# A change to a kernel

A Trainium2 kernel in raw Bass. Each change is traced through the code before it is run; then its result is given, and at the end why.

## The inputs

From the reference program:

~~~python
kernel_name = 'mk_perceiver_d1_seqx_r4_5c6122'
~~~

The reference program's inputs, by name, type and shape:

~~~text
x: float32 [8, 64, 256]
ctx_1024: float32 [8, 1601, 256]
L0_xattn_Wq: float32 [256, 256]
L0_xattn_bq: float32 [256]
L0_xattn_Wk: float32 [256, 256]
L0_xattn_bk: float32 [256]
L0_xattn_Wv: float32 [256, 256]
L0_xattn_bv: float32 [256]
L0_xattn_Wo: float32 [256, 256]
L0_xattn_bo: float32 [256]
L0_attn_key: float32 [4, 512, 256]
L0_attn_value: float32 [4, 512, 256]
L0_attn_in_proj_weight: float32 [768, 256]
L0_attn_out_proj_weight: float32 [256, 256]
L0_ffn_Wg: float32 [256, 8]
L0_ffn_bg: float32 [8]
L0_ffn_W1: float32 [8, 256, 1024]
L0_ffn_b1: float32 [8, 1024]
L0_ffn_W2: float32 [8, 1024, 256]
L0_ffn_b2: float32 [8, 256]
~~~

## The kernel

This version passes the check below. Parts that the changes do not touch are left out, as marked.

~~~python
from contextlib import ExitStack
import concourse.bass as bass
from concourse import mybir
F32 = mybir.dt.float32
F32R = mybir.dt.float32r
BF16 = mybir.dt.bfloat16
ACT = mybir.ActivationFunctionType
ALU = mybir.AluOpType
AX = mybir.AxisListType
P = 128
B, Q, D = 8, 64, 256
S = 1601
H, DK = 16, 16
DC = D // P
HG = P // DK
G = H // HG
PAIRS = HG // 2
TOK = B * Q
TT = TOK // P
KT = -(-S // P)
ROWS = [min(P, S - P * k) for k in range(KT)]
CW = 402
CH = [0, 400, 800, S - CW]
NC = len(CH)
EDGE = [0] + [c + CW for c in CH]
ROW_TILES = 2
RT = P // ROW_TILES
RH = HG // ROW_TILES
E, HID = 8, 1024
HC = HID // P
EPS = 1e-5
# ... lines 32 to 39 stand in the diff
PIECES = 4
PIECE = DC * HID // PIECES
K_AT = {k: [k] for k in range(K_UNITS)}
V_AT = {3: [0, 1]} | {k: [k - 2] for k in range(4, KT)}
def in_order(counts):
    return {k: range(sum(n for j, n in counts.items() if j < k), sum(n for j, n in counts.items() if j <= k))
            for k in counts}
# ... lines 47 to 57 stand in the diff
LAST_V_AT = 1
CHAIN_AT = {3: ["y1"], 5: ["xt1"], 6: ["qk", "v"], 8: ["s0"], 10: ["st00", "st01"], 12: ["s1"], 13: ["st10", "st11"],
            15: ["o0"], 16: ["o1"], 18: ["y2"], 20: ["xt2"], 21: ["router"], 24: ["gt"], 25: ["b2"]}
CHAIN_AT_LAST = {2: ["y1"], 4: ["xt1"], 5: ["qk", "v"], 7: ["s0"], 8: ["st00", "st01"], 10: ["s1"],
                 11: ["st10", "st11"], 12: ["o0", "o1"], 14: ["y2"], 16: ["xt2"], 17: ["router"], 19: ["gt"],
# ... lines 63 to 70 left out
SECOND_HI_AT, SECOND_LO_AT = 4, 7
EXP_FROM, EXP_TO = 5, 7
LAST_ROWS_AT = 13
# ... lines 74 to 80 stand in the diff
        self.banks = banks
        self.chain = chain
        self.after_shift = after_shift
        self.before = before
        self.at = {}
# ... lines 86 to 95 left out
    def counts(self, n):
        a = sum(self.by_act[:n])
        return n, a, n - a
    def bank_of(self, n):
        return self.banks[n % len(self.banks)]
    def total(self):
        return self.counts(len(self.by_act))
    def wait_filled(self, eng, sem, n):
        eng.wait_ge(sem, self.before[0] + n + 1)
    def wait_read_act(self, eng, by_act, kind):
        n = next(n for s in range(STEPS) for n, k, _ in self.at[s] if k == kind)
        eng.wait_ge(by_act, self.before[1] + self.counts(n + 1)[1])
    def wait_shift(self, eng, by_act, bi):
        if bi == 0:
            eng.wait_ge(by_act, self.before[1] - self.after_shift)
# ... lines 111 to 119 left out
    def wait_free(self, eng, by_act, by_dve, n):
# ... lines 121 to 127 left out
        if self.by_act[n - ring]:
            eng.wait_ge(by_act, self.before[1] + a)
        else:
            eng.wait_ge(by_dve, self.before[2] + d)
def alternate(a, b):
    row = []
    while a or b:
        row += a[:1] + b[:1]
        a, b = a[1:], b[1:]
    return row
def step_units(k, own, following, chain):
# ... lines 139 to 141 left out
    others = [("K", u) for u in K_AT.get(k, [])] if following else []
    others += [(c, 0) for c in chain]
    row = m + others
# ... lines 145 to 148 left out
def unit_of_max(u):
# ... lines 150 to 152 left out
    width = EDGE[c + 1] - EDGE[c]
    return c, g, r * (PAIRS // ROW_TILES) + i, width + width % 2
def add(a, b, times=1):
    return tuple(x + times * y for x, y in zip(a, b))
# ... lines 157 to 172 stand in the diff
        return Units(add(start, middle_total, t - 1), 2, CHAIN_AT)
    last = Units(add(start, middle_total, TT - 2), 1, CHAIN_AT_LAST)
    tail = Units(add(last.before, last.total()), 0, CHAIN_ALONE, False, banks=ALONE_BANKS)
    return prologue, first, middle, last, tail
PROLOGUE, FIRST, MIDDLE, LAST, TAIL = runs()
def perceiver_kernel(nc, x, ctx_t, w_t, wg_t, biases, bo_row, bg_row, w1, b1, w2, b2, eye, masks, causal, out):
    stack = ExitStack()
    with stack:
        def sem(name):
            return stack.enter_context(nc.semaphore(name))
        def sb(name, shape, dt=F32, where=stack):
            return where.enter_context(nc.sbuf_tensor(name, shape, dt))
        ident = sb("ident", [P, P])
        ones_bf = sb("ones_bf", [P, P], BF16)
        ident_bf = sb("ident_bf", [P, P], BF16)
        ones_f = sb("ones_f", [P, P])
        zero = sb("zero", [P, 1])
        neg_half = sb("neg_half", [P, TT])
# ... lines 191 to 194 left out
        bias_sb = sb("bias_sb", [P, 3, DC])
# ... lines 196 to 201 left out
        x_all = sb("x_all", [P, TT, D])
# ... lines 203 to 205 left out
        w_sb = sb("w_sb", [P, 6, DC, D])
# ... lines 207 to 210 left out
        mean_var = sb("mean_var", [P, TT, 2])
        var_eps = sb("var_eps", [P, TT])
        rstd = sb("rstd", [P, TT])
        x1 = sb("x1", [P, D])
        xn = sb("xn", [P, D])
        xn_t = sb("xn_t", [P, DC, P])
# ... lines 217 to 233 left out
        earlier = sb("earlier", [P, E, E])
        gate_tile = sb("gate_tile", [P, E])
        gates_t = sb("gates_t", [E, P])
        attn = ExitStack()
        with attn:
            wk_hi = sb("wk_hi", [P, DC, D], F32R, attn)
            wk_lo = sb("wk_lo", [P, DC, D], F32R, attn)
            wv_hi = sb("wv_hi", [P, DC, D], F32R, attn)
            wv_lo = sb("wv_lo", [P, DC, D], F32R, attn)
            q_hi = sb("q_hi", [P, B, G, Q], F32R, attn)
            q_lo = sb("q_lo", [P, B, G, Q], F32R, attn)
# ... lines 245 to 253 left out
            prob_sum = sb("prob_sum", [P, G * 512], F32, attn)
            qbd_hi = sb("qbd_hi", [P, 2, G, RH, Q], F32R, attn)
            qbd_lo = sb("qbd_lo", [P, 2, G, RH, Q], F32R, attn)
            maxes = sb("maxes", [P, G * PAIRS, NC], F32, attn)
            neg_max = sb("neg_max", [P, G * PAIRS], F32, attn)
# ... lines 259 to 266 stand in the diff
            w_hi_0 = sb("w_hi_0", [P, 2, DC * HID], F32R, moe)
            w_lo_0 = sb("w_lo_0", [P, 2, DC * HID], F32R, moe)
            raw_1 = sb("raw_1", [P, 2, DC * HID], F32, moe)
            h_raw = sb("h_raw", [P, 2, TOK], F32, moe)
            h_hi = sb("h_hi", [P, 4, TOK], F32R, moe)
# ... lines 272 to 275 left out
            w_hi = [w_hi_0, sb("w_hi_1", [P, 2, DC * HID], F32R, moe)]
            w_lo = [w_lo_0, sb("w_lo_1", [P, 2, DC * HID], F32R, moe)]
        bank = stack.enter_context(nc.psum_tensor("bank", [P, 8, 512], F32))
# ... lines 279 to 285 stand in the diff
        consts_made = sem("consts_made")
        exponent_made = sem("exponent_made")
        kv_weights_split = sem("kv_weights_split")
        stats_ready = sem("stats_ready")
        rstd_ready = sem("rstd_ready")
        xn_ready = sem("xn_ready")
        xt_psum = sem("xt_psum")
        xt_ready = sem("xt_ready")
        q_psum = sem("q_psum")
        q_hi_done = sem("q_hi_done")
        q_split = sem("q_split")
        bo_psum = sem("bo_psum")
# ... lines 298 to 300 left out
        filled = sem("filled")
        read_act = sem("read_act")
        read_dve = sem("read_dve")
# ... lines 304 to 313 left out
        xn1_ready = sem("xn1_ready")
# ... lines 315 to 317 left out
        xn2_ready = sem("xn2_ready")
# ... lines 319 to 335 left out
        def is_first(b):
            return isinstance(b, int) and b == 0
        def sum_probabilities(engine, eng, b, k, s, pieces):
# ... lines 339 to 344 left out
            for i in range(pieces):
                cols = slice(i * G * 512 // pieces, (i + 1) * G * 512 // pieces)
                acc = prob_sum[0:ROWS[k], cols] if k else zero[:, 0:1].broadcast_to([P, G * 512 // pieces])
                ins = engine.tensor_tensor(prob_sum[0:ROWS[k], cols], probs[0:ROWS[k], s % 2, cols], acc[0:ROWS[k]],
                                           ALU.add)
# ... lines 350 to 356 stand in the diff
                sp.dma_start(ctx_raw[:, c % 2, :, 0:EDGE[c + 1] - EDGE[c]],
                             ctx_t[b, :, :, EDGE[c]:EDGE[c + 1]]).then_inc(ctx_in[c % 2], 16)
# ... lines 359 to 374 stand in the diff
                for bi in range(2):
                    for c in range(NC):
                        load(2 * t + bi, c)
            sp.wait_ge(scores_done, (B - 1) * KT + LAST_V_AT + 2)
            load_expert(0, 0)
            load_expert(1, 1)
            with sp.Fori(1, E // 2) as p:
                for i in range(2):
                    sp.wait_ge(w_split, (2 * p + i - 1) * 2 * PIECES)
                    load_expert(2 * p + i, i)
            sp.wait_ge(y_taken, E)
            sp.dma_start(out, x_all[:, :, :]).then_inc(stored, 16)
            sp.wait_ge(stored, 16)
        @block.gpsimd
        def _(pool):
            nc.gpsimd.memset(zero[:, :], 0.0).then_inc(consts_made, 1)
            nc.gpsimd.memset(neg_half[:, :], -0.5).then_inc(exponent_made, 1)
            nc.gpsimd.memset(ones_bf[:, :], 1.0).then_inc(consts_made, 1)
# ... lines 393 to 405 stand in the diff
                for s in range(STEPS):
                    bi, k = divmod(s, KT)
# ... lines 408 to 430 stand in the diff
                units.wait_filled(act, filled, n)
                if kind == "K":
                    c, g = divmod(u, G)
                    nc.scalar.activation(k_hi[parity][:, g, EDGE[c]:EDGE[c + 1]], src[:, EDGE[c] - CH[c]:CW],
                                         ACT.Identity, bias=bias_sb[:, 1, g:g + 1]).then_inc(k_hi_done, 1)
                elif kind in ("V", "VL"):
                    nc.scalar.activation(v_sb[0:ROWS[u], u * D:u * D + D], src[0:ROWS[u], 0:D],
                                         ACT.Copy).then_inc(read_act, 1)
# ... lines 439 to 445 stand in the diff
                    nc.scalar.activation(k2_t[:, :, :], src[:, G * P:2 * G * P].rearrange("p (g n) -> p g n", g=G),
                                         ACT.Copy)
                    nc.scalar.activation(q2_t[:, :, :], src[:, 0:G * P].rearrange("p (g n) -> p g n", g=G),
                                         ACT.Copy, scale=SCALE).then_inc(read_act, 1)
                elif kind == "v":
                    nc.scalar.activation(v2[:, :], src[:, 0:D], ACT.Copy).then_inc(read_act, 1)
                elif kind.startswith("st"):
                    bi, g = int(kind[2]), int(kind[3])
                    rows = slice(bi * Q, bi * Q + Q)
                    nc.scalar.activation(probs2[rows, g * 512:g * 512 + 512], src[rows, :], ACT.Exp)\
                        .then_inc(read_act, 1)
                elif kind == "xt2":
                    nc.scalar.activation(xn_t[:, :, :].rearrange("p c n -> p (c n)"), src[:, 0:D],
                                         ACT.Copy).then_inc(read_act, 1)
                    act.wait_ge(read_act, units.before[1] + units.counts(n + 1)[1])
                    nc.scalar.activation(xn2_hi[:, :, bass.ds(t * P, P)], xn_t[:, :, :], ACT.Copy)\
                        .then_inc(xn2_hi_done, 1)
                elif kind == "router":
                    act.wait_ge(negmax_ready, t + 1)
                    nc.scalar.activation(logits[:, :], src[:, 0:E], ACT.Exp, bias=row_max[:, :],
                                         accum_out=row_sum[:, :]).then_inc(read_act, 1)
                elif kind == "gt":
                    nc.scalar.activation(gates_t[:, :], src[0:E, 0:P], ACT.Copy).then_inc(read_act, 1)
            def step(units, s, t, b, parity):
                for n, kind, u in units.at[s]:
# ... lines 471 to 490 stand in the diff
                w, part = divmod(j, PIECES)
                if j == 0:
                    act.wait_ge(w_in[i], count)
                at = slice(part * PIECE, part * PIECE + PIECE)
                nc.scalar.activation(w_hi[i][:, w, at], raw_sb[i][:, w, at], ACT.Copy).then_inc(w_hi_done, 1)
            def gelu(e, c, n, at, width, wait):
# ... lines 497 to 502 left out
            def tile(t, units, more):
                for s in range(STEPS):
# ... lines 505 to 514 left out
                    nc.scalar.activation(probs[0:ROWS[k], s % 2, :].rearrange("p (g n) -> p g n", g=G),
                                         bank[0:ROWS[k], 0:ROW_TILES, :], ACT.Exp,
                                         scale=SCALE).then_inc(exp_done, 1)
                    step(units, s, t - 1, b + 1, (bi + 1) % 2)
                    if more == bi == 1 and k in SPLIT_W_AT:
# ... lines 520 to 525 stand in the diff
            tile(TT - 1, LAST, 1)
            act.wait_ge(late_in, LATE_DMAS * 16)
            def alone(s):
                for m, kind, u in TAIL.at[s]:
                    unit(TAIL, m, kind, u, TT - 1, B, 0)
# ... lines 531 to 569 left out
        def _(dve):
# ... lines 571 to 575 left out
            def statistics(src, at=0):
                link(nc.vector.bn_stats(stats[:, at, :], src))
                nc.vector.memset(unused[:, :], 0.0)
                link(nc.vector.bn_aggr(mean_var[:, at, :], stats[:, at, :]))
            def normalize(dst, src, n, done, at=0):
                dve.wait_ge(rstd_ready, n)
                nc.vector.tensor_scalar(dst, src, mean_var[:, at, 0:1], rstd[:, at:at + 1], ALU.subtract,
                                        ALU.mult).then_inc(done, 1)
            def split_lo(b, c):
                dve.wait_ge(ctx_hi_done, b * NC + c + 1)
                nc.vector.tensor_tensor(ctx_lo[:, :, EDGE[c]:EDGE[c + 1]], ctx_raw[:, c % 2, :, 0:EDGE[c + 1] - EDGE[c]],
                                        ctx_hi[:, :, EDGE[c]:EDGE[c + 1]].bitcast(F32),
                                        ALU.subtract).then_inc(ctx_lo_done, 1)
            def own_heads(src, read, count):
                both = src.rearrange("p (w s q) -> p w s q", w=2 * G, s=2)
                link(nc.vector.tensor_scalar(odd, both[:, :, 1, :], mask_sb[:, HG + 1:HG + 2], None, ALU.mult))
                nc.vector.scalar_tensor_tensor(out=own, in0=both[:, :, 0, :], scalar=mask_sb[:, HG:HG + 1],
                                               in1=odd, op0=ALU.mult, op1=ALU.add).then_inc(read, 1)
                dve.wait_ge(read, count)
            def divide_heads(dst, done):
                link(nc.vector.reciprocal(own[:, G:2 * G, :], own[:, G:2 * G, :]))
                nc.vector.tensor_tensor(dst, own[:, 0:G, :], own[:, G:2 * G, :], ALU.mult).then_inc(done, 1)
            def on_diagonal(dst, values, done):
                nc.vector.tensor_tensor(dst, ident[:, :].unsqueeze(1).broadcast_to([P, G * PAIRS, P]),
                                        values.unsqueeze(2).broadcast_to([P, G * PAIRS, P]), ALU.mult).then_inc(done, 1)
# ... lines 601 to 605 left out
            def spread_queries(b, parity):
                mask = row_mask[:, :].unsqueeze(1).unsqueeze(3).broadcast_to([P, G, RH, Q])
                for part, dst in ((q_hi, qbd_hi), (q_lo, qbd_lo)):
                    values = part[:, bass.ds(b, 1)].rearrange("p b g q -> p (b g) q").bitcast(F32)
# ... lines 610 to 617 stand in the diff
                    nc.vector.scalar_tensor_tensor(
                        out=k_lo[parity][:, g, EDGE[c]:EDGE[c + 1]], in0=src[:, EDGE[c] - CH[c]:CW],
                        scalar=bias_sb[:, 1, g:g + 1], in1=k_hi[parity][:, g, EDGE[c]:EDGE[c + 1]].bitcast(F32),
                        op0=ALU.add, op1=ALU.subtract).then_inc(read_dve, 1)
                elif kind == "router":
                    units.wait_filled(dve, filled, n)
# ... lines 624 to 632 left out
                units.wait_filled(dve, filled, n)
                if kind == "M":
                    c, g, j, width = unit_of_max(u)
                    nc.vector.tensor_reduce(maxes[:, g * PAIRS + j, c:c + 1], src[:, 0:width], AX.X,
                                            ALU.max).then_inc(read_dve, 1)
                elif kind in ("y1", "y2"):
                    x_tile = x_all[:, bass.ds(t, 1), :].rearrange("p a n -> p (a n)")
                    nc.vector.tensor_tensor(x1[:, :], src[:, 0:D], x_tile if kind == "y1" else x1[:, :],
                                            ALU.add).then_inc(read_dve, 1)
                elif kind in ("s0", "s1"):
                    nc.vector.tensor_tensor(masked[:, :, :], src.rearrange("p (n k) -> p n k", k=Q),
                                            causal_sb[:, :].unsqueeze(1).broadcast_to([P, G * PAIRS, Q]),
                                            ALU.add).then_inc(read_dve, 1)
# ... lines 646 to 653 left out
            def after_units(units, s, *kinds):
                for n, kind, _ in units.at[s]:
                    if kinds and kind not in kinds:
                        continue
                    if kind in ("y1", "y2", "s0", "s1"):
                        dve.wait_ge(read_dve, units.before[2] + units.counts(n + 1)[2])
                    if kind in ("y1", "y2"):
                        statistics(x1[:, :])
                        nc.vector.tensor_scalar(var_eps[:, 0:1], mean_var[:, 0, 1:2], EPS, None,
                                                ALU.add).then_inc(stats_ready, 1)
# ... lines 664 to 667 left out
            def route(units, t):
                units.wait_read_act(dve, read_act, "router")
# ... lines 670 to 679 left out
                                               op0=ALU.is_lt, op1=ALU.mult).then_inc(gates_ready, 1)
                dve.wait_ge(gates_ready, t + 1)
                nc.vector.tensor_copy(gates[:, bass.ds(t, 1), :].rearrange("p a n -> p (a n)"), gate_tile[:, :])
# ... lines 683 to 691 stand in the diff
                    if units is TAIL:
                        spread_own_queries(1, qbd2_alone)
                if "st01" in before and units is not TAIL:
                    units.wait_read_act(dve, read_act, "st01")
# ... lines 696 to 733 stand in the diff
            for k in range(1, FIRST_STEPS):
# ... lines 735 to 740 stand in the diff
            dve.wait_ge(bo_psum, 1)
            link(nc.vector.tensor_tensor(bo_all[:, :], bank[0:1, O, 0:D], bo_sb[:, :], ALU.add))
            def split_w(i, n, j):
                w, part = divmod(j, PIECES)
                at = slice(part * PIECE, part * PIECE + PIECE)
# ... lines 746 to 751 stand in the diff
                    b = 2 * t + bi
                    if more == bi == 1:
                        sum_probabilities(nc.vector, dve, b, k, s, 1)
# ... lines 755 to 760 stand in the diff
                        at = (bi + 1) % 2 * Q
                        own_heads(bank[:, O, :], o_read, b)
                    if k == FIND_SHIFT_AT and more > bi:
                        n = max(n for j in range(s) for n, kind, _ in units.at[j] if kind == "M")
                        dve.wait_ge(read_dve, units.before[2] + units.counts(n + 1)[2])
                        find_shift()
                    for m, kind, u in units.at[s]:
                        unit(units, m, kind, u, t - 1, b + 1, (bi + 1) % 2)
                    if k == 1 and not is_first(b):
                        divide_heads(o_t[:, :, at:at + Q], o_ready)
# ... lines 771 to 776 stand in the diff
                        split_w(0, SPLIT_W_AT.index(k), SPLIT_W_AT.index(k))
            tile(0, FIRST, 2, False)
            for t in range(1, TT - 1):
                tile(t, MIDDLE(t), 2, True)
            tile(TT - 1, LAST, 1, True)
            dve.wait_ge(denom_done, B)
            own_heads(bank[:, O, :], o_read, B)
            divide_heads(o_t[:, :, Q:2 * Q], o_ready)
            def gated_sum(e, first, last, at):
                for t in range(first, last):
                    ins = nc.vector.scalar_tensor_tensor(
                        out=x_all[:, t, :], in0=bank[:, at + t // 2, (t % 2) * D:(t % 2) * D + D],
                        scalar=gates[:, t, bass.ds(e, 1)], in1=x_all[:, t, :], op0=ALU.mult, op1=ALU.add)
                ins.then_inc(y_taken, 1)
            def split_h(c, n, width, wait):
# ... lines 792 to 795 left out
                nc.vector.tensor_tensor(h_lo[:, c % 4, 0:width], h_raw[:, c % 2, 0:width],
                                        h_hi[:, c % 4, 0:width].bitcast(F32), ALU.subtract).then_inc(h_split, 1)
# ... lines 798 to 844 left out
        def _(pe):
            def split_product(dst, pairs, start=True, stop=True, **more):
                n = 0
                for (a_hi, a_lo), (b_hi, b_lo) in pairs:
                    for lhs, rhs in ((a_hi, b_hi), (a_hi, b_lo), (a_lo, b_hi)):
                        n += 1
                        last = nc.tensor.matmul(dst, lhs, rhs, start=(start and n == 1),
                                                stop=(stop and n == 3 * len(pairs)), **more)
                return last
            def weigh_heads(dst_bank, at, lhs, p_rows, start, stop, place):
                for g in range(G):
                    for j in range(PAIRS):
                        m = place(g, j)
                        ins = nc.tensor.matmul(dst_bank[32 * j:32 * j + 32, (at + g) * P:(at + g + 1) * P], lhs(g, j),
# ... lines 859 to 864 left out
                r, i = divmod(j, PAIRS // ROW_TILES)
                return (r * G + g) * (PAIRS // ROW_TILES) + i
            def transposes(dst):
# ... lines 868 to 873 stand in the diff
                if kind == "K":
                    c, g = divmod(u, G)
                    pe.wait_ge(ctx_lo_done, b * NC + c + 1)
                    cols, keys = slice(g * P, g * P + P), slice(CH[c], CH[c] + CW)
                    ins = split_product(dst[:, 0:CW], [((wk_hi[:, d, cols], wk_lo[:, d, cols]),
                                                        (ctx_hi[:, d, keys], ctx_lo[:, d, keys])) for d in range(DC)])
                elif kind == "X":
                    if u == 0:
                        pe.wait_ge(shift_ready, b + 1)
                    ins = nc.tensor.matmul(dst[:, :], ones_bf[:, :],
                                           shift[:, u * PAIRS:(u + 1) * PAIRS].rearrange("p j c -> p (j c)"),
# ... lines 885 to 890 stand in the diff
                    ins = split_product(dst[0:ROWS[u], 0:D], [((ctx_hi[:, d, keys], ctx_lo[:, d, keys]),
                                                               (wv_hi[:, d, :], wv_lo[:, d, :])) for d in range(DC)])
                elif kind == "M":
                    c, g, j, width = unit_of_max(u)
# ... lines 895 to 899 left out
                    ins = nc.tensor.matmul(dst[:, 0:width],
                                           qbd_hi[rows, parity, g, 2 * i:2 * i + 2, :].rearrange("p s q -> p (s q)"),
                                           k_hi[parity][rows, g, EDGE[c + 1] - width:EDGE[c + 1]],
                                           start=True, stop=True)
                elif kind == "y1":
                    pe.wait_ge(o_ready, 2 * t + 2)
# ... lines 906 to 911 stand in the diff
                elif kind == "qk":
                    units.wait_read_act(pe, read_act, "xt1")
                    for w in range(2):
                        for g in range(G):
                            for c in range(DC):
                                ins = nc.tensor.matmul(dst[:, (w * G + g) * P:(w * G + g + 1) * P],
                                                       w_sb[:, 2 + w, c, g * P:g * P + P], xn_t[:, c, :],
                                                       start=(c == 0), stop=(c == DC - 1))
                elif kind == "v":
                    for c in range(DC):
                        ins = nc.tensor.matmul(dst[:, 0:D], xn_t[:, c, :], w_sb[:, 4, c, :], start=(c == 0),
                                               stop=(c == DC - 1))
                elif kind in ("s0", "s1"):
# ... lines 925 to 927 left out
                    units.wait_read_act(pe, read_act, "qk")
                    for g in range(G):
                        for j in range(PAIRS):
                            m = g * PAIRS + j
                            ins = nc.tensor.matmul(dst[:, m * Q:m * Q + Q],
                                                   own_queries[:, g, 2 * j:2 * j + 2, :].rearrange("p s q -> p (s q)"),
                                                   k2_t[:, g, bi * Q:bi * Q + Q], start=True, stop=True)
                elif kind.startswith("st"):
# ... lines 936 to 944 left out
                    ins = nc.tensor.matmul(half, causal_bf[:, :], ident_bf[:, :].unsqueeze(1).broadcast_to([P, PAIRS, P]),
                                           start=False, stop=True)
                elif kind in ("o0", "o1"):
# ... lines 948 to 953 left out
                    ins = weigh_heads(dst, G, lambda g, j: ones_f[rows, 0:32], probs2[rows, :], False, True,
                                      by_group)
                elif kind == "y2":
                    pe.wait_ge(o2_ready, 2 * (t + 1))
                    for g in range(G):
                        ins = nc.tensor.matmul(dst[:, 0:D], o2_t[:, g, :], w_sb[:, 5, g, :], start=(g == 0),
                                               stop=(g == G - 1))
                elif kind == "xt2":
                    pe.wait_ge(xn2_ready, t + 1)
                    ins = transposes(dst)
                elif kind == "router":
# ... lines 965 to 967 left out
                    ins = nc.tensor.matmul(dst[:, 0:E], ones_f[0:1, :], bg_sb[:, :], start=False, stop=True)
                elif kind == "gt":
                    pe.wait_ge(gates_ready, t + 1)
                    ins = nc.tensor.transpose(dst[0:E, 0:P], gate_tile[:, :], ident[:, :])
                elif kind == "b2":
                    units.wait_read_act(pe, read_act, "gt")
                    ins = nc.tensor.matmul(dst[:, 0:D], gates_t[:, :], b2_sb[:, :], start=True, stop=True)
                ins.then_inc(filled, 1)
            def scores(units, b, bi, k):
# ... lines 977 to 980 left out
                if k == 0:
                    units.wait_shift(pe, read_act, bi)
                    units.wait_keys(pe, read_dve, bi)
                keys = slice(k * P, k * P + rows)
                for g in range(G):
                    for part in range(4):
                        for r in range(ROW_TILES):
# ... lines 988 to 994 left out
                            ins = nc.tensor.matmul(bank[0:rows, r, g * RH * Q:(g + 1) * RH * Q], stays, moves,
                                                   start=(part == 0), stop=(part == 3))
                ins.then_inc(scores_done, 1)
            def weigh(b, bi, k):
# ... lines 999 to 1004 left out
                weigh_heads(bank[:, O, :], 0, lambda g, j: v_sb[rows, k * D + g * P + 32 * j:k * D + g * P + 32 * j + 32],
                            probs[rows, buf, :], k == 0, k == KT - 1, by_row_tile).then_inc(pv_done, 1)
            def denominators(b):
                pe.wait_ge(summed, (b + 1) * KT)
                weigh_heads(bank[:, O, :], G, lambda g, j: ones_f[:, 0:32], prob_sum[:, :], False, True,
                            by_row_tile).then_inc(denom_done, 1)
            def prepare(k):
                for n, kind, u in PROLOGUE.at[k]:
# ... lines 1013 to 1036 stand in the diff
                for s in range(STEPS):
                    bi, k = divmod(s, KT)
                    b = 2 * t + bi
# ... lines 1040 to 1047 left out
                        unit(units, n, kind, u, t - 1, b + 1, (bi + 1) % 2)
                    if k == 0 and not is_first(b):
                        weigh(b - 1, (bi + 1) % 2, KT - 1)
# ... lines 1051 to 1056 stand in the diff
            tile(TT - 1, LAST)
            weigh(B - 1, 1, KT - 1)
            denominators(B - 1)
            def hidden(i, c, at, first, last):
# ... lines 1061 to 1065 left out
            def output(i, c, n, at, first, last):
                pe.wait_ge(h_split, n + 1)
                cols = slice(c * D, c * D + D)
                for t in range(first, last):
                    toks = slice((t - first) * P, (t - first) * P + P)
                    ins = split_product(bank[:, at + t // 2, (t % 2) * D:(t % 2) * D + D],
# ... lines 1072 to 1074 left out
                ins.then_inc(y_chunk, 1)
# ... lines 1076 to 1131 left out
def kernel(**a):
# ... lines 1133 to 1144 left out
    row = np.arange(P)
# ... lines 1146 to 1168 left out
~~~

## The check

Each version is built for the chip and then run in the instruction-level simulator with its race detector on. The run must end, and the outputs must be finite and agree with the reference within bounds. A version can fail by a data race, a semaphore race, a deadlock, NaN or inf, wrong values, a read of memory that it has not written, or a refusal by the build. The simulator fills memory that was never written with NaN and refuses most reads of bytes that still belong to an earlier tile.

## Change 1, to the kernel above

~~~diff
--- before.py
+++ after.py
@@ -32,8 +32,8 @@
 SCALE = 0.25
 FAR = -1e30
 STEPS = 2 * KT
-CONST_DMAS, LATE_DMAS = 2, 6
-CONSTS_MADE = 4
+CONST_DMAS, LATE_DMAS = 2, 7
+CONSTS_MADE = 3
 RING_BANKS = range(2, 7)
 SUM_PIECES = 4
 K_UNITS = G * NC
@@ -47,11 +47,24 @@
 M_PAIRS = K_UNITS * PAIRS // ROW_TILES
 M_AT = in_order({1: 2, 2: 2, 3: 2, 4: 1, 5: 2, 6: 2, 7: 1, 8: 2, 9: 2})
 SPLIT_AT = {2: (1, 3), 6: (2, 0), 8: (2, 1), 11: (2, 2)}
-FIRST_K = {0: [0, 1], 1: [2, 3], 2: [4, 5], 3: [6, 7]}
-FIRST_V = {1: [0], 2: [1], 3: [2, 3], 4: [4, 5], 5: [6, 7], 6: [8, 9], 7: [10]}
-FIRST_M = in_order({1: 2, 2: 2, 3: 3, 4: 3, 5: 2, 6: 2, 7: 2})
-FIRST_SPLIT = {0: [(0, 0), (0, 1)], 1: [(0, 2)], 2: [(0, 3)], 5: [(1, 0)], 7: [(1, 1)], 8: [(1, 2)]}
-FIRST_STEPS = 10
+FIRST_ORDER = [
+    [("K", 0)],
+    [("K", 1)],
+    [("M", 0), ("K", 2), ("M", 1), ("V", 0)],
+    [("M", 2), ("K", 3), ("M", 3), ("V", 1)],
+    [("M", 4), ("K", 4), ("M", 5), ("V", 2)],
+    [("M", 6), ("K", 5), ("M", 7), ("V", 3)],
+    [("M", 8), ("K", 6), ("M", 9), ("V", 4)],
+    [("M", 10), ("K", 7), ("M", 11), ("V", 5)],
+    [("M", 12), ("V", 6), ("M", 13), ("M", 14), ("V", 7), ("M", 15)],
+    [("V", 8), ("V", 9), ("X", 0), ("X", 1), ("V", 10)],
+]
+FIRST_STEPS = len(FIRST_ORDER)
+FIRST_SPLIT = {1: [(0, 1)], 3: [(0, 2)], 5: [(0, 3)], 9: [(1, 0)]}
+FIRST_V_SPLIT_AT = 2
+FIRST_TILE_SPLIT = {0: (1, 1), 1: (1, 2)}
+REST_STATS_AT = 0
+REST_CHAIN = {3: ["p1"], 5: ["r1"], 6: ["p2"], 8: ["r2"], 9: ["p3"], 11: ["r3"]}
 SHIFT_AT = KT - 1
 FIND_SHIFT_AT = KT - 3
 OWN_V = {0: 11, 1: 12}
@@ -74,7 +87,7 @@
 SPLIT_W_AT = [5, 6, 7, 8, 9, 10, 11, 12]
 def both_tiles(pairs):
     return [("M", ROW_TILES * u + r) for u in pairs for r in range(ROW_TILES)]
-READ_BY_ACT = {"v", "V", "VL", "X", "xt1", "qk", "st00", "st01", "st10", "st11", "xt2", "router", "gt"}
+READ_BY_ACT = {"p1", "p2", "p3", "v", "V", "VL", "X", "xt1", "qk", "st00", "st01", "st10", "st11", "xt2", "router", "gt"}
 class Units:
     def __init__(self, before, batch_after, chain, own=True, after_shift=len(V_AT[SHIFT_AT]), banks=RING_BANKS):
         chain = chain or {}
@@ -157,16 +170,12 @@
 def runs():
     prologue = Units((0, 0, 0), 0, None, False)
     order = []
-    for s in range(FIRST_STEPS):
-        others = [("K", u) for u in FIRST_K.get(s, [])] + [("V", u) for u in FIRST_V.get(s, [])]
-        row = alternate([[o] for o in others], [both_tiles([u]) for u in FIRST_M.get(s, [])])
-        row = [u for part in row for u in part]
-        if s == FIRST_STEPS - 1:
-            row = [("X", g) for g in range(G)]
+    for s, units in enumerate(FIRST_ORDER):
+        row = [u for kind, n in units for u in (both_tiles([n]) if kind == "M" else [(kind, n)])]
         prologue.at[s] = [(len(order) + i, *r) for i, r in enumerate(row)]
         order += [kind for kind, _ in row]
     prologue.by_act = [k in READ_BY_ACT for k in order]
-    first = Units(prologue.total(), 2, None, after_shift=0)
+    first = Units(prologue.total(), 2, REST_CHAIN, after_shift=1)
     start = add(first.before, first.total())
     middle_total = Units(start, 2, CHAIN_AT).total()
     def middle(t):
@@ -259,8 +268,6 @@
             shift = sb("shift", [P, G * PAIRS, P], BF16, attn)
             shift_rows = sb("shift_rows", [P, 2, G, 512], BF16, attn)
             w_raw = sb("w_raw", [P, 2, DC, D], F32, attn)
-            xn_all = sb("xn_all", [P, TT, D], F32, attn)
-            xn_all_t = sb("xn_all_t", [P, DC, TOK], F32, attn)
         moe = ExitStack()
         with moe:
             raw_0 = sb("raw_0", [P, 2, DC * HID], F32, moe)
@@ -279,7 +286,9 @@
         O = 7
         consts_in = sem("consts_in")
         late_in = sem("late_in")
-        kv_weights_in = sem("kv_weights_in")
+        k_weights_in = sem("k_weights_in")
+        v_weights_in = sem("v_weights_in")
+        rest_in = sem("rest_in")
         weights_in = sem("weights_in")
         x_in = sem("x_in")
         ctx_in = [sem(f"ctx_in{i}") for i in range(2)]
@@ -350,7 +359,7 @@
             ins.then_inc(summed, 1)
         @block.sync
         def _(sp):
-            sp.dma_start(x_all[:, :, :], x).then_inc(x_in, 16)
+            sp.dma_start(x_all[:, 0:1, :], x[:, 0:1, :]).then_inc(x_in, 16)
             def load(b, c):
                 if not (is_first(b) and c < 2):
                     sp.wait_ge(ctx_lo_done, b * NC + c - 1)
@@ -359,16 +368,19 @@
             def load_expert(e, i):
                 sp.dma_start(raw_sb[i][:, 0], w1[e]).then_inc(w_in[i], 16)
                 sp.dma_start(raw_sb[i][:, 1], w2[e]).then_inc(w_in[i], 16)
-            sp.dma_start(w_raw[:, :, :, :], w_t[:, 6:8]).then_inc(kv_weights_in, 16)
+            sp.dma_start(w_raw[:, 0], w_t[:, 6]).then_inc(k_weights_in, 16)
+            load(0, 0)
             sp.dma_start(ident[:, :], eye).then_inc(consts_in, 16)
-            load(0, 0)
             sp.dma_start(bias_sb[:, :, :], biases).then_inc(consts_in, 16)
             load(0, 1)
+            sp.dma_start(w_raw[:, 1], w_t[:, 7]).then_inc(v_weights_in, 16)
             for dst, src in ((bo_sb[:, :], bo_row), (bg_sb[:, :], bg_row), (wg_sb[:, :, :], wg_t),
                              (b1_sb[:, :, :], b1), (b2_sb[:, :], b2), (causal_sb[:, :], causal)):
                 sp.dma_start(dst, src).then_inc(late_in, 16)
-            for c in range(2, NC):
-                load(0, c)
+            load(0, 2)
+            sp.dma_start(x_all[:, 1:TT, :], x[:, 1:TT, :]).then_inc(rest_in, 16)
+            load(0, 3)
+            sp.dma_start(w_sb[:, 1:6], w_t[:, 1:6]).then_inc(late_in, 16)
             for c in range(NC):
                 load(1, c)
             with sp.Fori(1, TT) as t:
@@ -393,13 +405,13 @@
             nc.gpsimd.memset(ones_f[:, :], 1.0).then_inc(consts_made, 1)
             pool.dma_start(mask_sb[:, :], masks).then_inc(weights_in, 16)
             pool.dma_start(w_sb[:, 0], w_t[:, 0]).then_inc(weights_in, 16)
-            pool.dma_start(w_sb[:, 1:6], w_t[:, 1:6]).then_inc(weights_in, 16)
             pool.wait_ge(exponent_made, 1)
-            def inverse_root(n, width=1):
+            def inverse_root(n, first=0, width=1):
                 pool.wait_ge(stats_ready, n)
-                nc.gpsimd.tensor_tensor(rstd[:, 0:width], var_eps[:, 0:width], neg_half[:, 0:width],
+                at = slice(first, first + width)
+                nc.gpsimd.tensor_tensor(rstd[:, at], var_eps[:, at], neg_half[:, at],
                                         ALU.pow).then_inc(rstd_ready, 1)
-            inverse_root(1, TT)
+            inverse_root(1)
             pool.wait_ge(consts_made, CONSTS_MADE)
             pool.wait_ge(rstd_ready, 1)
             def tile(t, more, chain):
@@ -408,23 +420,34 @@
                     b = 2 * t + bi
                     if not more == bi == 1:
                         sum_probabilities(nc.gpsimd, pool, b, k, s, SUM_PIECES)
+                    if t == 0 and s == REST_STATS_AT:
+                        inverse_root(2, 1, TT - 1)
                     if "y1" in chain.get(s, []):
-                        inverse_root(2 * t)
+                        inverse_root(2 * t + 1)
                     if "y2" in chain.get(s, []):
-                        inverse_root(2 * t + 1)
+                        inverse_root(2 * t + 2)
             tile(0, 2, {})
             for t in range(1, TT - 1):
                 tile(t, 2, CHAIN_AT)
             tile(TT - 1, 1, CHAIN_AT_LAST)
-            inverse_root(2 * TT)
             inverse_root(2 * TT + 1)
+            inverse_root(2 * TT + 2)
         @block.scalar
         def _(act):
             def split_hi(b, c):
                 act.wait_ge(ctx_in[c % 2], 16 * (2 * b + c // 2 + 1))
                 nc.scalar.activation(ctx_hi[:, :, EDGE[c]:EDGE[c + 1]], ctx_raw[:, c % 2, :, 0:EDGE[c + 1] - EDGE[c]],
                                      ACT.Copy).then_inc(ctx_hi_done, 1)
+            def queries_hi(src, t):
+                for g in range(G):
+                    nc.scalar.activation(q_hi[:, 2 * t:2 * t + 2, g, :],
+                                         src[:, g * P:g * P + P].rearrange("p (b q) -> p b q", b=2),
+                                         ACT.Identity, bias=bias_sb[:, 0, g:g + 1]).then_inc(q_hi_done, 1)
             def unit(units, n, kind, u, t, b, parity):
+                if kind[0] == "r" and kind != "router":
+                    units.wait_filled(act, filled, n)
+                    queries_hi(bank[:, units.bank_of(n), :], int(kind[1]))
+                    return
                 if kind == "M" or kind in ("y1", "s0", "s1", "o0", "o1", "y2", "b2"):
                     return
                 src = bank[:, units.bank_of(n), :]
@@ -439,7 +462,7 @@
                 elif kind == "X":
                     nc.scalar.activation(shift_rows[:, parity, u, :], src, ACT.Copy,
                                          scale=1.0 / RT).then_inc(read_act, 1)
-                elif kind == "xt1":
+                elif kind == "xt1" or kind[0] == "p":
                     nc.scalar.activation(xn_t[:, :, :].rearrange("p c n -> p (c n)"), src[:, 0:D],
                                          ACT.Copy).then_inc(read_act, 1)
                 elif kind == "qk":
@@ -471,20 +494,18 @@
                     if not (kind == "X" and units is not PROLOGUE):
                         unit(units, n, kind, u, t, b, parity)
             def prepare(k):
-                for b, c in FIRST_SPLIT.get(k, []) if k else []:
+                for b, c in FIRST_SPLIT.get(k, []):
                     split_hi(b, c)
                 step(PROLOGUE, k, 0, 0, 0)
-            for b, c in FIRST_SPLIT[0]:
-                split_hi(b, c)
+            split_hi(0, 0)
             act.wait_ge(consts_in, CONST_DMAS * 16)
             act.wait_ge(consts_made, CONSTS_MADE)
             act.wait_ge(xt_psum, 1)
-            nc.scalar.activation(xn_all_t[:, :, :], bank[:, 0:DC, :], ACT.Copy).then_inc(xt_ready, 1)
+            nc.scalar.activation(xn_t[:, :, :].rearrange("p c n -> p (c n)"), bank[:, 0, 0:D], ACT.Copy)\
+                .then_inc(xt_ready, 1)
             prepare(0)
             act.wait_ge(q_psum, 1)
-            for g in range(G):
-                nc.scalar.activation(q_hi[:, :, g, :], bank[:, g, :].rearrange("p (b q) -> p b q", b=B),
-                                     ACT.Identity, bias=bias_sb[:, 0, g:g + 1]).then_inc(q_hi_done, 1)
+            queries_hi(bank[:, 1, :], 0)
             for k in range(1, FIRST_STEPS):
                 prepare(k)
             def split_w(i, count, j):
@@ -520,6 +541,8 @@
                         split_w(0, 32, SPLIT_W_AT.index(k))
                     if k in SPLIT_AT and (more == 2 or more > bi and SPLIT_AT[k][0] == 1):
                         split_hi(b + SPLIT_AT[k][0], SPLIT_AT[k][1])
+                    if is_first(b) and k in FIRST_TILE_SPLIT:
+                        split_hi(*FIRST_TILE_SPLIT[k])
             tile(0, FIRST, 2)
             for t in range(1, TT - 1):
                 tile(t, MIDDLE(t), 2)
@@ -610,8 +633,18 @@
                     ins = nc.vector.tensor_tensor(dst[:, parity], values.unsqueeze(2).broadcast_to([P, G, RH, Q]),
                                                   mask, ALU.mult)
                 ins.then_inc(qbd_ready, 1)
+            def queries_lo(src, t, done):
+                for g in range(G):
+                    dve.wait_ge(q_hi_done, G * t + g + 1)
+                    nc.vector.scalar_tensor_tensor(
+                        out=q_lo[:, 2 * t:2 * t + 2, g, :], in0=src[:, g * P:g * P + P].rearrange("p (b q) -> p b q", b=2),
+                        scalar=bias_sb[:, 0, g:g + 1], in1=q_hi[:, 2 * t:2 * t + 2, g, :].bitcast(F32), op0=ALU.add,
+                        op1=ALU.subtract).then_inc(q_split if g < G - 1 else done, 1)
             def unit(units, n, kind, u, t, b, parity):
                 src = bank[:, units.bank_of(n), :]
+                if kind[0] == "r" and kind != "router":
+                    queries_lo(src, int(kind[1]), read_dve)
+                    return
                 if kind == "K":
                     c, g = divmod(u, G)
                     dve.wait_ge(k_hi_done, b * K_UNITS + u + 1)
@@ -683,9 +716,9 @@
             def chain_between(units, s, t):
                 before = units.chain.get(s - 1, [])
                 if "y1" in before:
-                    normalize(xn[:, :], x1[:, :], 2 * t + 2, xn1_ready)
+                    normalize(xn[:, :], x1[:, :], 2 * t + 3, xn1_ready)
                 if "y2" in before:
-                    normalize(xn[:, :], x1[:, :], 2 * t + 3, xn2_ready)
+                    normalize(xn[:, :], x1[:, :], 2 * t + 4, xn2_ready)
                 if "qk" in before:
                     units.wait_read_act(dve, read_act, "qk")
                     spread_own_queries(0, qbd2)
@@ -696,38 +729,38 @@
                     spread_own_queries(1, qbd2)
                 if "router" in before:
                     route(units, t)
-            dve.wait_ge(x_in, 16)
-            for t in range(TT):
-                statistics(x_all[:, t, :], t)
-            nc.vector.tensor_scalar(var_eps[:, :], mean_var[:, :, 1], EPS, None, ALU.add).then_inc(stats_ready, 1)
-            dve.wait_ge(kv_weights_in, 16)
-            for w, hi, lo in ((0, wk_hi, wk_lo), (1, wv_hi, wv_lo)):
+            def variances(first, last):
+                for t in range(first, last):
+                    statistics(x_all[:, t, :], t)
+                nc.vector.tensor_scalar(var_eps[:, first:last], mean_var[:, first:last, 1], EPS, None,
+                                        ALU.add).then_inc(stats_ready, 1)
+            def split_weights(w, hi, lo):
                 link(nc.vector.tensor_copy(hi[:, :, :], w_raw[:, w]))
                 nc.vector.tensor_tensor(lo[:, :, :], w_raw[:, w], hi[:, :, :].bitcast(F32),
                                         ALU.subtract).then_inc(kv_weights_split, 1)
-            for t in range(TT):
-                normalize(xn_all[:, t, :], x_all[:, t, :], 1, xn_ready, t)
-            dve.wait_ge(consts_in, CONST_DMAS * 16)
-            nc.vector.tensor_copy(ident_bf[:, :], ident[:, :]).then_inc(consts_made, 1)
+            dve.wait_ge(x_in, 16)
+            variances(0, 1)
+            dve.wait_ge(k_weights_in, 16)
+            split_weights(0, wk_hi, wk_lo)
+            normalize(xn[:, :], x_all[:, 0, :], 1, xn_ready)
             def find_shift():
                 link(nc.vector.tensor_reduce(neg_max[:, :], maxes[:, :, :], AX.X, ALU.max, negate=True))
                 on_diagonal(shift[:, :, :], neg_max[:, :], shift_ready)
             def prepare(k):
-                for b, c in FIRST_SPLIT.get(k, []):
-                    split_lo(b, c)
                 if k == FIRST_STEPS - 1:
                     dve.wait_ge(read_dve, PROLOGUE.total()[2])
                     find_shift()
+                if k == FIRST_V_SPLIT_AT:
+                    dve.wait_ge(v_weights_in, 16)
+                    split_weights(1, wv_hi, wv_lo)
+                for b, c in FIRST_SPLIT.get(k, []):
+                    split_lo(b, c)
                 for n, kind, u in PROLOGUE.at[k]:
                     unit(PROLOGUE, n, kind, u, 0, 0, 0)
+            split_lo(0, 0)
             prepare(0)
-            for g in range(G):
-                dve.wait_ge(q_hi_done, g + 1)
-                nc.vector.scalar_tensor_tensor(
-                    out=q_lo[:, :, g, :], in0=bank[:, g, :].rearrange("p (b q) -> p b q", b=B),
-                    scalar=bias_sb[:, 0, g:g + 1], in1=q_hi[:, :, g, :].bitcast(F32), op0=ALU.add,
-                    op1=ALU.subtract).then_inc(q_split, 1)
-            dve.wait_ge(weights_in, 48)
+            queries_lo(bank[:, 1, :], 0, q_split)
+            dve.wait_ge(weights_in, 32)
             link(nc.vector.tensor_tensor(row_mask[:, :], mask_sb[:, 0:RH], mask_sb[:, RH:HG], ALU.add))
             dve.wait_ge(q_split, G)
             spread_queries(0, 0)
@@ -735,6 +768,7 @@
                 prepare(k)
             dve.wait_ge(late_in, LATE_DMAS * 16)
             nc.vector.tensor_copy(causal_bf[:, :], causal_sb[:, :])
+            nc.vector.tensor_copy(ident_bf[:, :], ident[:, :])
             link(nc.vector.memset(earlier[:, :, :], 0.0))
             for e in range(1, E):
                 nc.vector.memset(earlier[:, e, 0:e], 1.0)
@@ -746,6 +780,8 @@
                 dve.wait_ge(w_hi_done, n + 1)
                 nc.vector.tensor_tensor(w_lo[i][:, w, at], raw_sb[i][:, w, at], w_hi[i][:, w, at].bitcast(F32),
                                         ALU.subtract).then_inc(w_split, 1)
+            last_rest = max(n for s in range(KT) for n, kind, _ in FIRST.at[s] if kind[0] == "r")
+            rest_queries_read = FIRST.before[2] + FIRST.counts(last_rest + 1)[2]
             def tile(t, units, more, chain):
                 for s in range(STEPS):
                     bi, k = divmod(s, KT)
@@ -755,6 +791,8 @@
                     if k == 0 and more > bi:
                         if not is_first(b):
                             dve.wait_ge(scores_done, b * KT)
+                            dve.wait_ge(q_split, G + TT - 1)
+                            dve.wait_ge(read_dve, rest_queries_read)
                         spread_queries(b + 1, (bi + 1) % 2)
                     if k == 1 and not is_first(b):
                         dve.wait_ge(denom_done, b)
@@ -771,6 +809,18 @@
                     after_units(units, s)
                     if chain:
                         chain_between(units, s, t - 1)
+                    if t == 0 and s == REST_STATS_AT:
+                        dve.wait_ge(rest_in, 16)
+                        variances(1, TT)
+                    for kind in units.chain.get(s + 1, []):
+                        if kind[0] == "p":
+                            tile_of = int(kind[1])
+                            if tile_of > 1:
+                                n = next(n for j in range(s) for n, kind, _ in units.at[j] if kind == f"p{tile_of - 1}")
+                                units.wait_filled(dve, filled, n)
+                            normalize(xn[:, :], x_all[:, tile_of, :], 2, xn_ready, tile_of)
+                    if is_first(b) and k in FIRST_TILE_SPLIT:
+                        split_lo(*FIRST_TILE_SPLIT[k])
                     if k - 1 in SPLIT_AT and (more == 2 or more > bi and SPLIT_AT[k - 1][0] == 1):
                         split_lo(b + SPLIT_AT[k - 1][0], SPLIT_AT[k - 1][1])
                     if more == bi == 1 and k in SPLIT_W_AT:
@@ -868,6 +918,12 @@
                 for c in range(DC):
                     ins = nc.tensor.transpose(dst[:, c * P:c * P + P], xn[:, c * P:c * P + P], ident[:, :])
                 return ins
+            def own_queries_of(dst):
+                for g in range(G):
+                    for c in range(DC):
+                        ins = nc.tensor.matmul(dst[:, g * P:g * P + P], w_sb[:, 0, c, g * P:g * P + P], xn_t[:, c, :],
+                                               start=(c == 0), stop=(c == DC - 1))
+                return ins
             def unit(units, n, kind, u, t, b, parity):
                 dst = bank[:, units.bank_of(n), :]
                 units.wait_free(pe, read_act, read_dve, n)
@@ -885,6 +941,8 @@
                                            start=True, stop=True)
                 elif kind in ("V", "VL"):
                     keys = slice(u * P, u * P + ROWS[u])
+                    if units is PROLOGUE and u == 0:
+                        pe.wait_ge(kv_weights_split, 2)
                     if kind == "V":
                         c = next(c for c in range(NC) if EDGE[c + 1] >= keys.stop)
                         pe.wait_ge(ctx_lo_done, b * NC + c + 1)
@@ -906,6 +964,12 @@
                     for g in range(G):
                         nc.tensor.matmul(dst[:, 0:D], o_t[:, g, :], w_sb[:, 1, g, :], start=(g == 0), stop=False)
                     ins = nc.tensor.matmul(dst[:, 0:D], ones_f[0:1, :], bo_all[:, :], start=False, stop=True)
+                elif kind[0] == "p":
+                    pe.wait_ge(xn_ready, int(kind[1]) + 1)
+                    ins = transposes(dst)
+                elif kind[0] == "r" and kind != "router":
+                    units.wait_read_act(pe, read_act, f"p{kind[1]}")
+                    ins = own_queries_of(dst)
                 elif kind == "xt1":
                     pe.wait_ge(xn1_ready, t + 1)
                     ins = transposes(dst)
@@ -1013,24 +1077,13 @@
                     unit(PROLOGUE, n, kind, u, 0, 0, 0)
             pe.wait_ge(consts_in, CONST_DMAS * 16)
             pe.wait_ge(consts_made, CONSTS_MADE)
-            pe.wait_ge(xn_ready, TT)
-            for t in range(TT):
-                for c in range(DC):
-                    ins = nc.tensor.transpose(bank[:, c, t * P:t * P + P], xn_all[:, t, c * P:c * P + P], ident[:, :])
-            ins.then_inc(xt_psum, 1)
-            pe.wait_ge(kv_weights_split, 2)
+            pe.wait_ge(xn_ready, 1)
+            transposes(bank[:, 0, :]).then_inc(xt_psum, 1)
+            pe.wait_ge(kv_weights_split, 1)
             prepare(0)
-            pe.wait_ge(weights_in, 48)
+            pe.wait_ge(weights_in, 32)
             pe.wait_ge(xt_ready, 1)
-            for g in range(G):
-                for c in range(DC):
-                    ins = nc.tensor.matmul(bank[:, g, :], w_sb[:, 0, c, g * P:g * P + P], xn_all_t[:, c, :],
-                                           start=(c == 0), stop=(c == DC - 1))
-            ins.then_inc(q_psum, 1)
-            for c in range(DC):
-                ins = nc.tensor.matmul(bank[0:1, O, 0:D], bias_sb[:, 2, c:c + 1], w_sb[:, 1, c, :], start=(c == 0),
-                                       stop=(c == DC - 1))
-            ins.then_inc(bo_psum, 1)
+            own_queries_of(bank[:, 1, :]).then_inc(q_psum, 1)
             for k in range(1, FIRST_STEPS):
                 prepare(k)
             def tile(t, units):
@@ -1051,6 +1104,10 @@
                     if k >= 2:
                         weigh(b, bi, k - 1)
             pe.wait_ge(late_in, LATE_DMAS * 16)
+            for c in range(DC):
+                ins = nc.tensor.matmul(bank[0:1, O, 0:D], bias_sb[:, 2, c:c + 1], w_sb[:, 1, c, :], start=(c == 0),
+                                       stop=(c == DC - 1))
+            ins.then_inc(bo_psum, 1)
             tile(0, FIRST)
             for t in range(1, TT - 1):
                 tile(t, MIDDLE(t))
~~~

### Trace

1. Hunks in order.
 - Constants: `LATE_DMAS` 6→7, `CONSTS_MADE` 4→3.
 - `FIRST_ORDER` replaces the prologue tables; `FIRST_SPLIT` has other entries; `FIRST_TILE_SPLIT` and `REST_CHAIN` are new.
 - `READ_BY_ACT` gains p1..p3; `runs` gives FIRST a chain and `after_shift=1`.
 - `xn_all` and `xn_all_t` go.
 - Semaphores: `kv_weights_in` becomes `k_weights_in` and `v_weights_in`; `rest_in` is added.
 - SP: x in two parts, weights in two parts, `w_sb[:, 1:6]` moved from Pool to SP.
 - Pool: `inverse_root` counts shift by one.
 - ACT: `queries_hi`, r and p units, split order.
 - DVE: `queries_lo`, `variances`, `split_weights`, `ident_bf` copy moved, waits at `spread_queries`.
 - PE: p and r units, V wait, bo product moved.

2. Constants. `late_in`: six small loads plus `w_sb[:, 1:6]` make 7, so 112. ACT, DVE and PE wait for `LATE_DMAS * 16`. `weights_in`: mask and `w_sb[:, 0]` make 32, which is what DVE and PE now await. `consts_made` previously had three Pool increments (zero, ones_bf, ones_f) and one from DVE's `ident_bf`; 3 is the full total. The counts agree.

3. `ident_bf` is now written after `late_in`, before DVE's `link(memset(earlier))`. Its printed reader is the st unit on PE, first in MIDDLE(1). `causal_bf`, written immediately before it, has the same reader. The reader comes after DVE increments such as many `read_dve` counts, which PE meets through its waits. Closed by those later in-order DVE increments.

4. Prologue bank ring. Banks 2..6 serve units; q uses banks 0 and 1. The transposes go to `bank[:, 0, 0:256]` and q goes to `bank[:, 1, 0:256]`. DVE reads bank 1 in `queries_lo(..., q_split)`. The next PE writer of bank 1 is `scores` in tile 0, with banks 0 and 1. `scores` at k=0 runs `wait_shift(pe, read_act, 0)` and needs `qbd`/keys; PE also waited for `shift_ready` at X in step 9, which DVE issues after `queries_lo`. DVE waits `q_split` G before `spread_queries`, so its reads are done. ACT's bank-1 reads finish before `q_hi_done`, which DVE awaits. Closed.

5. Is `xn` overwritten early? Tile 0 goes to `xn`, PE transposes it, and p1's normalise comes at DVE step 2 of tile 0 (`chain.get(s+1)` with 3). `xt_psum` is awaited by ACT, and DVE passes `q_hi_done`, which follows `q_psum`; PE order carries the transposes. For p2, normalise is at s=5 after `wait_filled` of p1, found in `range(5)`: p1 sits at step 3. For p3 it is at s=8 after p2 at step 6. First y1 of MIDDLE normalises `xn` in tile 1, long after p3. Closed.

6. `xn_t`. ACT writes it for tile 0, and q (PE) reads it before `q_psum`, awaited by ACT. p1 is written by ACT at step 3; r1 reads at step 5 after `wait_read_act(pe, read_act, "p1")`. ACT writes p2 at step 6 only after `wait_filled` of p2, which PE issues after r1, and matmuls complete in program order as the Trainium skill states for TensorE. p3 against r2 is the same. Closed.

7. r units. r is not in `READ_BY_ACT`, so DVE's `read_dve` releases it. ACT's `queries_hi` increments `q_hi_done`, twice per tile. DVE awaits `G*t+g+1`: for t=1, 3 and 4, matching tile 0's 2. In `queries_lo` for r, g=0 increments `q_split` and g=1 increments `read_dve` once, as one unit needs. `q_split` total: tile 0 gives 2 (`done` is `q_split`), three others give 1 each: 5 = `G + TT - 1` with TT=4. DVE waits this at `k == 0` and not first b, which includes b=1 (s=13), after r3 at s=11. Rest queries for batch 2 are needed there: `spread_queries(b+1)` with b=1. Closed.

8. `rest_queries_read` uses `FIRST.at[s] for s in range(KT)`; KT is 13, and r3 is at 11. The generator has names `n, kind`, module constants available. The count is `before[2] + counts[2]`, through r3, which DVE itself increments. The DVE `step` for b=1 falls after it in order. No deadlock. Does ACT write `q_hi` under a reader? `spread_queries(1, 1)` at s=0 reads b=1, tile 0's columns, disjoint from tile 1's columns 2..3.

9. REST_STATS. DVE at s=0 runs `variances(1, 4)`: `statistics(..., t)` writes `mean_var` and `stats` at t, then `var_eps[:, 1:4]`, `stats_ready` 2. Is the RAW between the last `bn_aggr` and `tensor_scalar` ordered? `statistics` ends with `link`, whose body is left out but was the form used before. Pool: tile(0) s=0 does `sum_probabilities` first, then `inverse_root(2, 1, 3)`, `rstd_ready` 2. `sum_probabilities` at s=0 needs `exp_done`, which needs scores only. DVE's normalise waits `rstd_ready` 2 at s=2. No cycle: PE step 0 does not need p1 until step 3. Later counts: tile t-1's y1 statistics is 2(t-1)+3 = 2t+1, equal to Pool's `2*t+1`; normalise for t-1 waits `2(t-1)+3`. y2 gives 2t+2. TAIL: t = TT-1=3: y1 9 = `2*TT+1`. Agreement throughout.

10. `rstd[:, 0:1]` and `mean_var[:, 0]` later rewritten by y1: the tile 0 normalise is earlier on DVE, with later links. Closed.

11. Prologue splits. `split_lo(0,0)` then order (0,1) at 1, (0,2) at 3, (0,3) at 5, (1,0) at 9. K unit u has c=u//2: K2 at step 2 needs c=1, K4 at step 4 needs c=2, K6 at step 6 needs c=3. Step 3 V1 covers keys to 256, c=0. V3 (512) at step 5 needs c=1, V5 (768) at step 7 c=1; V6 (896) at step 8 needs c=2; V10 (1408) at step 9 needs c=3: EDGE of 1601 covers, EDGE[3]=1202, done at 5. `ctx_hi` columns for (1,0) are 0..402 and overwritten at step 9 before V8..V10, whose keys start at 1024. Prior readers: K0/K1 and V0..V3 (V3 spans 384..512, so includes 384..402) finished at step 5, and ACT/DVE have consumed `filled` past them. K2 and K3 read keys CH[1]=400 to 802, including 400,401, at steps 2 and 3. ACT's V evacuations order that. Closed.

12. ACT order against DVE's. ACT at step 1: `split_hi(0,1)` before the K1 unit; DVE step 1 `split_lo(0,1)` then K1. DVE step 2 waits `v_weights_in`, then splits V weights; PE V0 waits `kv_weights_split` 2. M0 in step 2 precedes and waits on nothing from V. The `units is PROLOGUE and u == 0` guard catches the first V. FIRST_TILE_SPLIT: (1,1) at k=0, (1,2) at k=1, then `SPLIT_AT[2]=(1,3)`: `split_lo` at k=3. Batch 1: (1,0)…(1,3) in order, counts 5..8. Overwrite of c=1 (402..802) happens in tile 0; V readers V3..V6 precede X, and ACT evacuated V10. c=2 spans 802..1202, with V6..V9; c=3 starts at 1202, read by V9, V10, and `OWN_V` 11 and 12 at k=0 and 1 in tile 0. (1,2) columns 802..1202 are not touched by V11 (1408..). (1,3) at k=2 follows V12 on ACT at k=1, as `SPLIT_AT` had it. Closed.

13. `after_shift=1`. With bi=0, `wait_shift` is `before[1] - after_shift`; the prologue's last ACT units are X0, X1, V10, so total minus 1 is exactly X1's count. The X cut closes. V10 is read at step k=11 by `weigh`; V11's and later counts serve it (those lines are omitted), and PE's bank reuse waits pass far beyond it.

14. The M order in step 8: M15 is last; `find_shift` at step 9 waits `PROLOGUE.total()[2]`, with K and M all in steps 0..8. X0 on PE waits `shift_ready`, after V8, V9. DVE at step 9 runs `find_shift`, then `split_lo(1,0)`; ACT at step 9 does `split_hi(1,0)` first, which waits `ctx_in[0]` 16·3. SP `load(1,0)` waits `ctx_lo_done` 3, given by step 3. No cycle. M15's K7 at step 7 precedes.

15. M2(c=0,g=1) needs K1, and `unit_of_max` u//8 pairs: `M` n covers both row tiles; K waits lie in omitted lines. M n=0,1→c0 g0; 2,3→c0 g1; 4→K2, issued in step 2. Ample.

16. DMA order: `w_raw[:, 1]` follows `load(0,1)`; `load(0,2)` waits `ctx_lo_done` 1, given by `split_lo(0,0)`, which needs only the first loads. `late_in` big load follows `load(0,3)`, which waits 2, from step 1. PE waits for late only after the prologue. The bo product then reads `w_sb[:, 1]` and `bias_sb`, into bank 7; `weigh` on bank O comes in tile 0 after. DVE reads `bank[0:1, O]` for bo before its tile 0. PE's first `weigh` at k=2 needs `exp_done` and no DVE step by itself. However, `qbd` for scores at k=0 is ready from the prologue, so PE's `weigh(0,0,0)` writes bank 7 by step 2.

17. Is that write ordered after DVE's read of bank 7? Formerly bo was filled early in the prologue, though DVE's read stood at the same place after `late_in`. Now PE's step 1 and 2 units must be checked: FIRST's K0 at steps 0.. needs `ctx_lo_done` NC+1 = 5, already from prologue step 9. K2 at step 2 needs c=1, `ctx_lo_done` 6, from `split_lo(1,1)` at tile 0 k=0 on DVE, after the bo read. K units run from K_AT[2]=[2], and in `tile` they appear before `weigh` at the same step, where `b + 1`=1 gives `NC + 2`. `weigh(0,0,0)` is issued at k=2 after that loop. DVE's bo add uses `link`, so its read completes first. Closed by K2's wait.

18. Riskiest accesses are that bank-7 reuse and the `xn_t` reuse of p/r, closed by K2's `ctx_lo_done` wait and `wait_filled` of p2. No fault has been found in the printed lines; the forecast is that the version passes, the omitted lines of `wait_free` leaving some doubt.

Verdict before the run: it passes the check (chance of passing: 73 in 100).

### Result

The version failed with a data race.

~~~text
PsumBankConflict: PSUM bank conflict (core 0): DVE READ(bank) and the earlier Activation READ(bank) both use PSUM bank 1, partitions 0-31, and nothing orders them: the earlier instruction is Activation instruction #5 and engine DVE is only synchronized with Activation instructions through #4.
Prior Instruction I-785 : ACT Activation out=[dt.float32r@q_hi_set+64:[[1024, 128], [128, 2], [1, 64]]] in=[dt.float32@bank_set+640:[[4096, 128], [1, 128]], dt.float32@bias_sb_set+1:[[6, 128], [1, 1]], 1, 0] func=ActivationFunctionType.Identity  update:S[q_hi_done]++1
Current Instruction I-2126 : DVE TensorScalarPtr wait:S[q_hi_done]>=1 out=[dt.float32r@q_lo_set:[[1024, 128], [128, 2], [1, 64]]] in=[dt.float32@bank_set+512:[[4096, 128], [1, 128]], dt.float32@bias_sb_set:[[6, 128], [1, 1]], dt.float32@q_hi_set:[[1024, 128], [128, 2], [1, 64]]] op0=AluOpType.add reverse0=False op1=AluOpType.subtract reverse1=False apply_transpose=False is_tensor_scalar_addr=False is_scalar_tensor_tensor=True is_tensor_tensor_scan=False negate_second_output=False  update:S[q_split]++1
~~~

## Trying a fix

The message pairs two reads of PSUM bank 1. I-785 is ACT's `queries_hi` for g=1, at `bank_set+640` with bias column 1; I-2126 is DVE's `queries_lo` for g=0, at `bank_set+512`, waiting only for `q_hi_done` 1. That count comes from ACT's g=0 activation, so ACT may still read columns 128 to 255 while DVE reads columns 0 to 127. Before the change group g had `bank[:, g, :]` to itself; `own_queries_of(bank[:, 1, :])` puts both groups in one bank, while `G * t + g + 1` kept the per-group wait. The Trainium skill's page on PSUM makes reads by two engines collide per bank and quadrant, even at disjoint columns. DVE must wait for ACT's last group. Mending the shared helper also covers r1, r2 and r3.

~~~diff
--- before.py
+++ after.py
@@ -635,6 +635,6 @@
                 ins.then_inc(qbd_ready, 1)
             def queries_lo(src, t, done):
+                dve.wait_ge(q_hi_done, G * t + G)
                 for g in range(G):
-                    dve.wait_ge(q_hi_done, G * t + g + 1)
                     nc.vector.scalar_tensor_tensor(
                         out=q_lo[:, 2 * t:2 * t + 2, g, :], in0=src[:, g * P:g * P + P].rearrange("p (b q) -> p b q", b=2),
~~~

The waits become 2, 4, 6 and 8, each the completion of ACT's g=1 read for that tile. ACT runs both groups without waiting for DVE between them, so no cycle arises, and PE reuses the bank only after DVE's later count. Increment totals and memory stay unchanged. The remaining risk is a second fault hidden by this early stop, in the prologue order, bank 7 or the left-out wait bodies; the printed counts there agree. Chance of passing: 80 in 100.

The patched version passed the check.

The pass confirms that the one wait on both of ACT's reads closes the reported conflict, and the check finds no second fault behind it; the patched version was not run on a chip. The patch cures the fault. It gives up only the overlap of ACT's g=1 read with DVE's g=0 read in one bank, which was the hazard itself. No run tested r1 to r3 alone. The printed lines show no further place to mend.

## Why change 1 failed

The deciding rule is in the message and on the Trainium skill's PSUM page: two engines may not access one bank and quadrant at once, reads against reads included. Before the change the same per-group wait was enough, because `bank[:, g, :]` kept ACT's later read in another bank. By that page a chip would be harmed if the reads overlap: `PSUM_COLLISION`, mostly with wrong read data. Not run on a chip.

The trace in hindsight. Step 4 went wrong. It saw that q goes to `bank[:, 1, 0:256]` and that ACT and DVE both read it, but tested only the next PE writer. "ACT's bank-1 reads finish before `q_hi_done`, which DVE awaits" treated the count as one event; it is two, and DVE's g=0 read awaits only the first. Step 7 even listed `G*t+g+1` for t=1 as 3 and 4 and checked the totals, not what the lower value leaves running, so its "Closed" was false as well. The diff's removed lines showed the protection that was lost.

Step 8 says DVE itself increments every count up to `rest_queries_read`, so that wait adds only completion, not cross-engine order; its finding holds. Step 17 misread a line: at k=2 the printed `weigh(b, bi, k - 1)` is `weigh(0, 0, 1)`, and the call that gives `weigh(0, 0, 0)` is not among the printed lines, so its "Closed by K2's wait" was not shown; the patched version leaves that access as it is and passed. Step 18 named the wrong riskiest accesses.

To carry over. When a change packs PSUM regions that had separate banks into one bank, recheck each per-piece wait between any two of PE, ACT and DVE by bank and quadrant, since accesses to disjoint columns still collide, two reads included.
